# A change to a kernel

A Trainium2 kernel in raw Bass. Each change is traced through the code before it is run; then its result is given, and at the end why.

## The inputs

The reference program's inputs, by name, type and shape:

~~~text
x: float32 [2, 1024, 256]
ctx_512: float32 [2, 77, 128]
g_xattn: float32 [2]
g_ffn: float32 [2]
L0_xattn_Wq: float32 [256, 256]
L0_xattn_bq: float32 [256]
L0_xattn_Wk: float32 [128, 256]
L0_xattn_bk: float32 [256]
L0_xattn_Wv: float32 [128, 256]
L0_xattn_bv: float32 [256]
L0_ffn_w1: float32 [256, 1024]
L0_ffn_b1: float32 [1024]
L0_ffn_w2: float32 [1024, 256]
L0_ffn_b2: float32 [256]
L1_xattn_Wq: float32 [256, 256]
L1_xattn_bq: float32 [256]
L1_xattn_Wk: float32 [128, 256]
L1_xattn_bk: float32 [256]
L1_xattn_Wv: float32 [128, 256]
L1_xattn_bv: float32 [256]
L1_xattn_Wo: float32 [256, 256]
L1_xattn_bo: float32 [256]
L1_ffn_wg: float32 [256, 8]
L1_ffn_w1: float32 [8, 256, 1024]
L1_ffn_b1: float32 [8, 1024]
L1_ffn_w2: float32 [8, 1024, 256]
L1_ffn_b2: float32 [8, 256]
~~~

## The kernel

This version passes the check below. Parts that the changes do not touch are left out, as marked.

~~~python
from contextlib import ExitStack
import concourse.bass as bass
from concourse import mybir
F32 = mybir.dt.float32
F32R = mybir.dt.float32r
BF16 = mybir.dt.bfloat16
I32 = mybir.dt.int32
U32 = mybir.dt.uint32
ALU = mybir.AluOpType
ACT = mybir.ActivationFunctionType
AX_X = mybir.AxisListType.X
P = 128
GRID8 = 1.5 * 2.0 ** 15
GRID2 = 1.5 * 2.0 ** 21
GRID0 = 1.5 * 2.0 ** 23
STEP = 0.25
# ... lines 17 to 22 stand in the diff
def flamingo_gated_two_layers(nc, x, ctx_512, g_xattn, g_ffn,
                              Wq0, bq0, Wk0, bk0, Wv0, bv0, w1_0, b1_0, w2_0, b2_0,
                              Wq1, bq1, Wk1, bk1, Wv1, bv1, Wo1, bo1, wg, w1, b1, w2, b2, out):
    B, S, D = x.shape
    KEYS, CD = ctx_512.shape[1:]
    FF = w1_0.shape[1]
    NE = wg.shape[1]
    TOK = B * S
    NT = TOK // P
    NC = NT // 4
    KD = D // P
    PAIRS = FF // (2 * P)
    HEADS, HD = 16, D // 16
    HH = HEADS // KD
    HK = HH * KEYS
    KJ = -(-HK // P)
    CAP = 2 * TOK // NE
    SLOT_TILES = NE * CAP // P
    KP = KEYS + 1
    NB_PAIRS = NC * PAIRS
# ... lines 43 to 47 left out
    normed_rows = nc.dram_tensor("normed_rows", [TOK, D], F32).ap()
    normed_tiles = normed_rows.rearrange("(t p) d -> p t d", p=P)
    with ExitStack() as ctx:
        def sb(name, shape, dt=F32):
            return ctx.enter_context(nc.sbuf_tensor(name, shape, dt))
        def sem(name):
            return ctx.enter_context(nc.semaphore(name))
        xr = sb("residual", [P, NT, D])
# ... lines 56 to 58 left out
        xn = sb("xn", [P, 2, 4, D])
# ... lines 60 to 63 left out
        tmp = sb("tmp", [P, 8192])
        kv = sb("kv", [P, 2 * 2 * HK])
        Vblk = sb("Vblk", [P, KJ, 4, P + HH])
# ... lines 67 to 70 left out
        wg_hi = sb("wg_hi", [P, KD, NE], F32R)
        wg_lo = sb("wg_lo", [P, KD, NE], F32R)
# ... lines 73 to 76 left out
        ident = sb("ident", [P, P])
# ... lines 78 to 81 left out
        tg = sb("tg", [P, 4])
        minus_half = sb("minus_half", [P, 4])
        st = sb("st", [P, 2, 4, 6])
# ... lines 85 to 87 left out
        slot_gate = sb("slot_gate", [P, SLOT_TILES])
        src_idx = sb("src_idx", [P, SLOT_TILES], I32)
        dst_idx = sb("dst_idx", [P, SLOT_TILES], I32)
        small = sb("small", [P, 64])
        PS = ctx.enter_context(nc.psum_tensor("PS", [P, 8, 512], F32))
        B1_0, B1, BK0, BQ0, BQ1, BK1 = 0, 8, 8 + 8 * NE, 10 + 8 * NE, 12 + 8 * NE, 14 + 8 * NE
        def view(a, *shape):
            n = 1
            for s in shape:
                n *= s
            v = tmp[:, a:a + n]
            names = " ".join(f"d{i}" for i in range(len(shape)))
            if len(shape) == 1:
                return v
            return v.rearrange(f"p ({names}) -> p {names}", **{f"d{i}": s for i, s in enumerate(shape)})
# ... lines 103 to 136 left out
        aB = view(0, 2, 2, 512)
        kB = view(2048, 2, 2, 512)
# ... lines 139 to 181 stand in the diff
        tD = view(4096, 4, D)
        T = PS[:, 0:2, :]
        H = PS[:, 2:6, :].rearrange("p (s f) n -> p s f n", s=2)
        O = PS[:, 6:8, :].rearrange("p b (t d) -> p (b t) d", d=D)
        SA = PS[:, 2, 0:4 * KP].rearrange("p (t n) -> p t n", t=4)
# ... lines 187 to 192 stand in the diff
        x_loaded = [sem(f"x_loaded{c}") for c in range(NC)]
        setup_loaded = sem("setup_loaded")
# ... lines 195 to 207 left out
        xn_ready = sem("xn_ready")
        xn_saved = [sem(f"xn_saved{s}") for s in range(2)]
        tr_ready = sem("tr_ready")
        xhi_ready = sem("xhi_ready")
        xlo_ready = sem("xlo_ready")
# ... lines 213 to 227 left out
        hT_used = sem("hT_used")
# ... lines 229 to 233 left out
        q_copied = sem("q_copied")
        c_scores = sem("c_scores")
        c_shift = sem("c_shift")
        c_exp = sem("c_exp")
# ... lines 238 to 240 left out
        c_copB = sem("c_copB")
        c_pv = sem("c_pv")
        c_conc = sem("c_conc")
        c_ctr = sem("c_ctr")
        c_ctcopied = sem("c_ctcopied")
        c_wo = sem("c_wo")
# ... lines 247 to 253 stand in the diff
        rt_hot = sem("rt_hot")
        rt_slots = sem("rt_slots")
# ... lines 256 to 265 stand in the diff
            elif stage == 1:
                eng.wait_ge(x1_ready, 4 * (c + 1))
            elif stage == 2:
                eng.wait_ge(x2_ready, c + 1)
# ... lines 270 to 276 stand in the diff
                eng.wait_ge(hid_ready, PAIRS * (c + 1))
# ... lines 278 to 284 stand in the diff
        N_SETUP = 18
        @block.sync
        def _(sp):
            def load(dst, src):
                sp.dma_start(dst, src).then_inc(setup_loaded, 16)
            sp.dma_start(xr[:, 0:4, :], xf[:, 0:4, :]).then_inc(x_loaded[0], 16)
# ... lines 291 to 308 left out
            sp.dma_start(wo[:, :, :], Wo1.rearrange("(k p) e -> p k e", p=P)).then_inc(late_loaded, 16)
            sp.dma_start(b2_bc[:, :], b2_0.partition_broadcast(P)).then_inc(late_loaded, 16)
            sp.dma_start(bo_bc[:, :], bo1.partition_broadcast(P)).then_inc(late_loaded, 16)
            def load_unit(u):
                p = u % PAIRS
                a, b = (w1_0, w2_0) if u < PAIRS else (w1[u // PAIRS - 1], w2[u // PAIRS - 1])
                if u >= 2:
                    sp.wait_ge(w_hi_ready, u - 1)
                    sp.wait_ge(w_lo_ready, u - 1)
                dst = w_raw[:, u % 2, :, :, :]
                sp.dma_start(dst[:, 0, :, :],
                             a.rearrange("(k p) f -> p k f", p=P)[:, :, 256 * p:256 * p + 256]
                             ).then_inc(raw_loaded[u % 2], 16)
# ... lines 322 to 338 stand in the diff
        def _(pool):
            def link(ins, n=[0]):
                n[0] += 1
                ins.then_inc(pool_chain, 1)
                pool.wait_ge(pool_chain, n[0])
            pool.memset(minus_half[:, :], -0.5).then_inc(consts_made, 1)
            link(pool.memset(ident[:, :], 0.0))
            pool.affine_select(out=ident[:, :], in_=ident[:, :], compare_op=ALU.not_equal, fill=1.0,
                               base=0, pattern=[[-1, P]], channel_multiplier=1).then_inc(consts_made, 1)
            pool.memset(ones_row[:, :], 1.0).then_inc(consts_made, 1)
            link(pool.memset(headmask, 1.0))
            link(pool.affine_select(out=headmask, in_=headmask, compare_op=ALU.is_ge, fill=0.0,
                                    base=0, pattern=[[-HD, HH]], channel_multiplier=1))
            pool.affine_select(out=headmask, in_=headmask, compare_op=ALU.is_ge, fill=0.0,
                               base=HD - 1, pattern=[[HD, HH]], channel_multiplier=-1).then_inc(consts_made, 1)
            link(pool.memset(rowmask, 1.0))
            link(pool.affine_select(out=rowmask, in_=rowmask, compare_op=ALU.is_ge, fill=0.0,
                                    base=0, pattern=[[P, KJ], [-KEYS, HH]], channel_multiplier=1))
            pool.affine_select(out=rowmask, in_=rowmask, compare_op=ALU.is_ge, fill=0.0,
                               base=KEYS - 1, pattern=[[-P, KJ], [KEYS, HH]],
                               channel_multiplier=-1).then_inc(consts_made, 1)
            pool.memset(ones_bf[:, :], 1.0).then_inc(consts_made, 1)
            link(pool.memset(tri[:, :], 1.0))
            pool.affine_select(out=tri[:, :], in_=tri[:, :], compare_op=ALU.is_ge, fill=0.0,
                               base=-1, pattern=[[1, P]], channel_multiplier=-1).then_inc(consts_made, 1)
            pool.wait_ge(consts_made, 7)
            def power(r):
                pool.wait_ge(var_ready, r + 1)
                pool.tensor_tensor(rstd[:, r % 2, :], ve[:, r % 2, :], minus_half[:, :],
                                   ALU.pow).then_inc(rstd_ready, 1)
            def low_parts(u):
                pool.wait_ge(w_hi_ready, u + 1)
                pool.tensor_tensor(w_lo[:, u % RING, :, :, :].rearrange("p a b c -> p (a b c)"),
                                   w_raw[:, u % 2, :, :, :].rearrange("p a b c -> p (a b c)"),
                                   w_hi[:, u % RING, :, :, :].rearrange("p a b c -> p (a b c)").bitcast(F32),
                                   ALU.subtract).then_inc(w_lo_ready, 1)
# ... lines 375 to 378 left out
            for g in range(NB_PAIRS + 1):
                if g < NB_PAIRS:
                    pool.wait_ge(gelu_ready, 2 * (g + 1))
                    pool.tensor_tensor(g1B[:, g % 2, :, :], g0B[:, g % 2, :, :], g1B[:, g % 2, :, :],
                                       ALU.subtract).then_inc(slope_ready, 1)
                    if g % PAIRS == 1:
                        power(NC + g // PAIRS + 1)
                if g >= 1:
                    k = g - 1
                    pool.wait_ge(hhi_ready, k + 1)
                    if k >= 4:
# ... lines 390 to 414 stand in the diff
                    pool.indirect_dma_start(xn[:, e % 2, j, :], None, normed_rows,
                                            bass.IndirectOffsetOnAxis(ap=src_idx[:, a:a + 1].bitcast(U32), axis=0),
                                            bounds_check=TOK - 1, oob_is_err=False).then_inc(gathered[e % 2], 16)
# ... lines 418 to 437 left out
        def _(act):
            def link(ins, n=[0]):
                n[0] += 1
                ins.then_inc(act_chain, 1)
                act.wait_ge(act_chain, n[0])
            def x_hi(r):
                act.wait_ge(tr_ready, r + 1)
                if r >= 2:
                    round_used(act, r - 2)
                act.activation(xT_hi[:, r % 2, :, :], T, ACT.Copy).then_inc(xhi_ready, 1)
            def high_parts(u):
                act.wait_ge(raw_loaded[u % 2], 32 * (u // 2 + 1))
                if u >= RING:
                    v = u - RING
                    last = NB_PAIRS if v < PAIRS else NB_PAIRS + v - PAIRS + 1
                    act.wait_ge(hT_used, last)
                if u == RING - 1:
                    act.wait_ge(a_scores, NC)
                act.activation(w_hi[:, u % RING, :, :, :].rearrange("p a b c -> p (a b c)"),
                               w_raw[:, u % 2, :, :, :].rearrange("p a b c -> p (a b c)"),
                               ACT.Copy).then_inc(w_hi_ready, 1)
# ... lines 459 to 470 left out
            for g in range(NB_PAIRS + 1):
# ... lines 472 to 481 left out
                if g >= 1:
                    k = g - 1
                    act.wait_ge(quant_ready, k + 1)
                    if k >= 4:
                        act.wait_ge(hT_used, k - 3)
                    act.activation(hT_hi[:, k % 4, :, :], kB[:, k % 2, :, :], ACT.Copy).then_inc(hhi_ready, 1)
            for t in range(NT + 2):
                if t < NT and t % 4 == 0:
                    act.wait_ge(q_ready, t // 4 + 1)
                    for m in range(KD):
                        act.activation(qT[:, m, :], T[:, m, :], ACT.Identity,
                                       bias=biasT[:, BQ1 + m:BQ1 + m + 1]).then_inc(q_copied, 1)
# ... lines 494 to 525 stand in the diff
            for G in range(NE * PAIRS):
                e, p = divmod(G, PAIRS)
                act.wait_ge(hid_ready, NB_PAIRS + G + 1)
                if G >= 2:
                    act.wait_ge(hlo_ready, NB_PAIRS + G - 1)
# ... lines 531 to 540 left out
        def _(dve):
            def link(ins, n=[0]):
                n[0] += 1
# ... lines 544 to 554 stand in the diff
                link(ins)
                dve.tensor_scalar(ve[:, r % 2, :], mv[:, r % 2, :, 1], LN_EPS, None, ALU.add).then_inc(var_ready, 1)
            def apply(r):
# ... lines 558 to 567 stand in the diff
            def x_lo(r):
                dve.wait_ge(xhi_ready, r + 1)
                dve.tensor_tensor(xT_lo[:, r % 2, :, :], T, xT_hi[:, r % 2, :, :].bitcast(F32),
                                  ALU.subtract).then_inc(xlo_ready, 1)
# ... lines 572 to 696 left out
            def shift(t):
# ... lines 698 to 711 left out
            def normalise(s):
                dve.wait_ge(c_pv, s + 1)
                pv = PV.rearrange("p (m n) -> p m n", m=2)
                rc = recC[:, s % 2, :].rearrange("p (m h) -> p m h", m=2)
                if s >= 2:
                    dve.wait_ge(c_ctr, s - 1)
                link(dve.reciprocal(rc, pv[:, :, P:P + HH]))
                dve.tensor_tensor(conc[:, s % 2, :].rearrange("p (m h d) -> p m h d", m=2, h=HH),
                                  pv[:, :, 0:P].rearrange("p m (h d) -> p m h d", h=HH),
                                  bcast(rc.unsqueeze(3), [P, 2, HH, HD]), ALU.mult).then_inc(c_conc, 1)
            def heads_residual(s):
                dve.wait_ge(c_wo, s + 1)
                y = yC[:, s % 2, :]
                dve.tensor_tensor(y, AT1[:, 256:512], bo_bc[:, :], ALU.add).then_inc(c_wofree, 1)
# ... lines 726 to 789 stand in the diff
                                        notfirst.rearrange("p e s -> p (e s)"), tile_count, 0.0,
                                        ALU.mult, ALU.add))
            link(dve.tensor_tensor(posall.rearrange("p e k t -> p (e k t)"),
                                   incl.rearrange("p e k t -> p (e k t)"), tile_count, ALU.subtract))
# ... lines 794 to 799 left out
            link(dve.scalar_tensor_tensor(out=bl, in0=al, scalar=-float(P), in1=posk, op0=ALU.mult, op1=ALU.add))
            ixf2 = ixf.rearrange("p k t -> p (k t)")
            link(dve.scalar_tensor_tensor(out=al, in0=ixf2, scalar=float(CAP // P), in1=al,
# ... lines 803 to 830 stand in the diff
                dve.wait_ge(hT_used, k - 3)
                dve.tensor_copy(hT_hi[:, k % 4, :, :], gD[:, G % 2, :, :]).then_inc(hhi_ready, 1)
                dve.wait_ge(hhi_ready, k + 1)
                dve.tensor_tensor(hT_lo[:, k % 4, :, :], gD[:, G % 2, :, :],
                                  hT_hi[:, k % 4, :, :].bitcast(F32), ALU.subtract).then_inc(hlo_ready, 1)
            def low_parts(u):
                dve.wait_ge(w_hi_ready, u + 1)
                dve.tensor_tensor(w_lo[:, u % RING, :, :, :].rearrange("p a b c -> p (a b c)"),
                                  w_raw[:, u % 2, :, :, :].rearrange("p a b c -> p (a b c)"),
# ... lines 840 to 845 stand in the diff
                dve.wait_ge(o_free, NC + e + 1)
                if e >= 2:
# ... lines 848 to 864 left out
        def _(pe):
            def split_mm(o, lhs, rhs, start, stop, skip=False):
                (lh, ll), (rh, rl) = lhs, rhs
                pe.matmul(o, lh, rh, start=start, stop=False, skip_group_check=skip)
                pe.matmul(o, lh, rl, start=False, stop=False, skip_group_check=skip)
                return pe.matmul(o, ll, rh, start=False, stop=stop, skip_group_check=skip)
            def transpose_x(r):
                if r < 4 * NC:
                    pe.wait_ge(xn_ready, r + 1)
# ... lines 874 to 889 stand in the diff
            for b in range(2):
                pe.transpose(PS[:, 2, KEYS * b:KEYS * (b + 1)], ctx_sb[0:KEYS, b, :], ident[0:KEYS, 0:KEYS])
            pe.transpose(PS[:, 2, 256:256 + NBR], bias_rows[0:NBR, :], ident[0:NBR, 0:NBR])
# ... lines 893 to 952 left out
            def hidden(g):
                r = NC + g // PAIRS if g < NB_PAIRS else 4 * NC + (g - NB_PAIRS) // PAIRS
                u = unit_of(g)
                pe.wait_ge(xlo_ready, r + 1)
                pe.wait_ge(w_lo_ready, u + 1)
                if 2 <= g < NB_PAIRS:
# ... lines 959 to 964 stand in the diff
                    for k in range(KD):
                        w = [a[:, u % RING, 0, k, P * f:P * f + P] for a in (w_hi, w_lo)]
                        ins = split_mm(H[:, g % 2, f, :], w, xT(r, k), k == 0, k == KD - 1)
                ins.then_inc(hid_ready, 1)
            def project(g):
# ... lines 970 to 974 left out
                elif p == 0:
                    pe.wait_ge(x1_ready, NT)
# ... lines 977 to 983 left out
                ins.then_inc(hT_used, 1)
            for g in range(NB_PAIRS + LAG):
# ... lines 986 to 989 left out
                if g >= LAG:
# ... lines 991 to 1007 stand in the diff
                        pe.wait_ge(o_free, NC)
                    else:
                        pe.wait_ge(c_shift, t)
                    for m, a, z, bank, col in score_pieces():
# ... lines 1012 to 1019 stand in the diff
                    e = eC[:, s % 2, :, :].rearrange("p h k -> p (h k)")
                    def turn(jj, dst):
                        m, j = divmod(jj, KJ)
                        n = min(P, HK - j * P)
                        return pe.transpose(dst[0:n, :], e[:, m * HK + j * P:m * HK + j * P + n], ident[:, :])
                    pe.wait_ge(c_exp, s + 1)
# ... lines 1026 to 1039 left out
                    if s >= 1:
                        pe.wait_ge(c_conc, s)
                    pv = PV.rearrange("p (m n) -> p m n", m=2)
                    for q, jj in enumerate(ORDER):
                        if q == 4:
# ... lines 1045 to 1089 stand in the diff
            for G in range(NE * PAIRS + LAG):
                if G < NE * PAIRS:
                    hidden(NB_PAIRS + G)
# ... lines 1093 to 1116 left out
~~~

## The check

Each version is built for the chip and then run in the instruction-level simulator with its race detector on. The run must end, and the outputs must be finite and agree with the reference within bounds. A version can fail by a data race, a semaphore race, a deadlock, NaN or inf, wrong values, a read of memory that it has not written, or a refusal by the build. The simulator fills memory that was never written with NaN and refuses most reads of bytes that still belong to an earlier tile.

## Change 1, to the kernel above

~~~diff
--- before.py
+++ after.py
@@ -17,6 +17,8 @@
 LN_EPS = 1e-5
 GATE_EPS = 1e-9
 ORDER = [0, 1, 2, 3, 5, 6, 7, 8, 4, 9]
+ROUNDS = ([(0, c) for c in range(4)] + [(1, c) for c in range(4)]
+          + [(2, 0), (2, 1), (2, 2), (3, 0), (2, 3), (3, 1), (3, 2), (3, 3)])
 LAG = 3
 def bcast(ap, shape):
     return ap.to_broadcast(shape)
@@ -139,43 +141,52 @@
         g0B = view(4096, 2, 2, 512)
         g1B = view(6144, 2, 2, 512)
         eC = view(0, 2, HEADS, KEYS)
-        eT = view(2464, 2, 2 * KJ, P)
+        eT = view(2464, 2 * KJ, P)
         qT = view(5024, KD, 512)
         conc = view(6048, 2, D)
         concT = view(6560, 2, KD, P)
         yC = view(7072, 2, D)
         nmaxC = view(7584, 2, HEADS)
         recC = view(7616, 2, HEADS)
+        lgT = view(7648, 512)
         Kblk = kv[:, :].rearrange("p (a b n) -> p a b n", a=2, b=2)
-        onehotB = view(0, 32, P)
-        onehotA = view(4096, 32, 32)
-        sel = view(5120, 32, 2, 32)
-        r_at = [7168]
-        def small_take(n):
-            v = tmp[:, r_at[0]:r_at[0] + n]
+        r_at = [3744]
+        def small_take(*shape):
+            n = 1
+            for d in shape:
+                n *= d
+            v = view(r_at[0], *shape)
             r_at[0] += n
-            assert r_at[0] <= 8192
             return v
-        logits = small_take(NT * NE).rearrange("p (t e) -> p t e", t=NT)
-        top = small_take(NT * NE).rearrange("p (t e) -> p t e", t=NT)
-        topi = small_take(NT * NE).rearrange("p (t e) -> p t e", t=NT)
-        gval = small_take(32).rearrange("p (k t) -> p k t", k=2)
-        ixf = small_take(32).rearrange("p (k t) -> p k t", k=2)
+        logits = small_take(NT, NE)
+        top = small_take(NT, NE)
+        topi = small_take(NT, NE)
+        elog = small_take(NT, NE)
+        gval = small_take(2, NT)
+        ixf = small_take(2, NT)
+        scr_idx = small_take(2, 32)
+        notfirst = small_take(NE, 2 * NT)
         posk = small_take(32)
         al = small_take(32)
-        bl = small_take(32)
-        scr_idx = small_take(64).rearrange("p (a n) -> p a n", a=2)
+        bl = small_take(16).bitcast(BF16)
         iota_e = small_take(NE)
         iota_a = small_take(32)
-        iota_b = small_take(P)
-        idp1 = small_take(NT)
+        iota_b = small_take(P // 2).bitcast(BF16)
+        part1 = small_take(1)
+        tile_no = small_take(NT)
         sume = small_take(NT)
-        maskf = view(0, NE, 2, NT)
-        incl = view(256, NE, 2, NT)
-        notfirst = view(512, NE, 2 * NT)
-        posall = view(768, NE, 2, NT)
-        elog = view(1024, NT, NE)
-        mask_bf = ctx.enter_context(nc.sbuf_tensor("mask_bf", [P, NE, 2, NT], BF16))
+        mask_bf = small_take(NE * NT).bitcast(BF16).rearrange("p (e k t) -> p e k t", e=NE, k=2)
+        assert r_at[0] <= 5024
+        r_at[0] = 0
+        maskf = small_take(NE, 2, NT)
+        incl = small_take(NE, 2, NT)
+        posall = small_take(NE, 2, NT)
+        gleft = small_take(2, NT)
+        gate_bf = small_take(3 * NT).bitcast(BF16).rearrange("p (a k t) -> p a k t", a=3, k=2)
+        onehotB = view(5120, 2048).bitcast(BF16).rearrange("p (q n) -> p q n", q=32)
+        sel_tok = view(7168, 1024).bitcast(BF16).rearrange("p (q a n) -> p q a n", q=32, a=2)
+        sel_gate = view(2048, 1536).bitcast(BF16).rearrange("p (q a n) -> p q a n", q=32, a=3)
+        onehotA = view(1024, 32, 32)
         b2e_bc = kv[:, 0:NE * D].rearrange("p (e d) -> p e d", e=NE)
         gD = view(0, 2, 2, 512)
         yD = view(2048, 2, 4, D)
@@ -187,6 +198,7 @@
         ATA = PS[:, 3, :]
         SC = PS[:, 2:5, :]
         AT0, AT1, PV = PS[:, 5, :], PS[:, 6, :], PS[:, 7, 0:2 * (P + HH)]
+        LG = PS[:, 1, 0:4 * NE].rearrange("p (t e) -> p t e", t=4)
         def score_pieces():
             return [(0, 0, 6 * KEYS, 0, 0), (0, 6 * KEYS, HK, 1, 0),
                     (1, 0, 4 * KEYS, 1, 2 * KEYS), (1, 4 * KEYS, HK, 2, 0)]
@@ -247,7 +259,10 @@
         c_wofree = sem("c_wofree")
         x3_ready = sem("x3_ready")
         out_init = sem("out_init")
+        lgT_ready = sem("lgT_ready")
+        lgT_copied = sem("lgT_copied")
         lg_ready = sem("lg_ready")
+        lg_copied = sem("lg_copied")
         rt_in = sem("rt_in")
         rt_exp = sem("rt_exp")
         rt_rank = sem("rt_rank")
@@ -256,10 +271,15 @@
         idx_ready = sem("idx_ready")
         b2e_loaded = sem("b2e_loaded")
         rt_consts = sem("rt_consts")
+        gates_read = sem("gates_read")
         gathered = [sem(f"gathered{s}") for s in range(2)]
         e_gelu = sem("e_gelu")
         y_ready = sem("y_ready")
         added = sem("added")
+        def round_of(stage, c):
+            return ROUNDS.index((stage, c))
+        def saves_before(r):
+            return sum(1 for q in range(r % 2, r, 2) if ROUNDS[q][0] == 3)
         def x_ready(eng, stage, c):
             if stage == 0:
                 eng.wait_ge(x_loaded[c], 16)
@@ -270,7 +290,7 @@
             else:
                 eng.wait_ge(x3_ready, 4 * (c + 1))
         def round_used(eng, r):
-            s, c = divmod(r, NC)
+            s, c = ROUNDS[r] if r < 4 * NC else (4, 0)
             if s == 0:
                 eng.wait_ge(a_scores, c + 1)
             elif s == 1:
@@ -278,7 +298,7 @@
             elif s == 2:
                 eng.wait_ge(q_ready, c + 1)
             elif s == 3:
-                eng.wait_ge(lg_ready, c + 1)
+                eng.wait_ge(lgT_ready, c + 1)
             else:
                 eng.wait_ge(hid_ready, NB_PAIRS + PAIRS * (r - 4 * NC + 1))
         block = ctx.enter_context(nc.Block())
@@ -322,17 +342,24 @@
                 sp.dma_start(dst[:, 1, :, :],
                              b[256 * p:256 * p + 256, :].rearrange("(f p) d -> p f d", p=P)
                              ).then_inc(raw_loaded[u % 2], 16)
-            for u in range(3 * PAIRS):
-                load_unit(u)
-            for c in range(NC):
+            def save(c):
                 sp.wait_ge(x3_ready, 4 * (c + 1))
                 sp.dma_start(out_tiles[:, 4 * c:4 * c + 4, :], xr[:, 4 * c:4 * c + 4, :]).then_inc(out_init, 16)
-                sp.wait_ge(xn_ready, 3 * NC + c + 1)
-                sp.dma_start(normed_tiles[:, 4 * c:4 * c + 4, :], xn[:, c % 2, :, :]).then_inc(xn_saved[c % 2], 16)
-                if c == NC - 1:
-                    sp.wait_ge(c_scores, NT)
-                    sp.dma_start(b2e_bc, b2.rearrange("e d -> (e d)").partition_broadcast(P)
-                                 .rearrange("p (e d) -> p e d", e=NE)).then_inc(b2e_loaded, 16)
+                r = round_of(3, c)
+                sp.wait_ge(xn_ready, r + 1)
+                sp.dma_start(normed_tiles[:, 4 * c:4 * c + 4, :], xn[:, r % 2, :, :]).then_inc(xn_saved[r % 2], 16)
+            for u in range(2 * PAIRS + 1):
+                load_unit(u)
+            save(0)
+            load_unit(2 * PAIRS + 1)
+            load_unit(2 * PAIRS + 2)
+            save(1)
+            load_unit(2 * PAIRS + 3)
+            save(2)
+            sp.wait_ge(c_scores, NT)
+            sp.dma_start(b2e_bc, b2.rearrange("e d -> (e d)").partition_broadcast(P)
+                         .rearrange("p (e d) -> p e d", e=NE)).then_inc(b2e_loaded, 16)
+            save(3)
             for u in range(3 * PAIRS, (NE + 1) * PAIRS):
                 load_unit(u)
         @block.gpsimd
@@ -390,25 +417,28 @@
                         pool.wait_ge(hT_used, k - 3)
                     pool.tensor_tensor(hT_lo[:, k % 4, :, :], kB[:, k % 2, :, :],
                                        hT_hi[:, k % 4, :, :].bitcast(F32), ALU.subtract).then_inc(hlo_ready, 1)
-            for c in range(NC):
-                low_parts(PAIRS + 2 * c)
-                power(2 * NC + c + 1)
-                low_parts(PAIRS + 2 * c + 1)
-            pool.wait_ge(x3_ready, 4 * NC)
+            pool.wait_ge(hT_used, NB_PAIRS)
             flag = dict(allow_small_or_imprecise_dtypes=True)
             pool.iota(iota_e, pattern=[[1, NE]], base=0, channel_multiplier=0, **flag).then_inc(rt_consts, 1)
             pool.iota(iota_a, pattern=[[1, 32]], base=0, channel_multiplier=0, **flag).then_inc(rt_consts, 1)
             pool.iota(iota_b, pattern=[[1, P]], base=0, channel_multiplier=0, **flag).then_inc(rt_consts, 1)
-            pool.iota(idp1, pattern=[[P, NT]], base=1, channel_multiplier=1, **flag).then_inc(rt_consts, 1)
+            pool.iota(part1, pattern=[[1, 1]], base=1, channel_multiplier=1, **flag).then_inc(rt_consts, 1)
+            pool.iota(tile_no, pattern=[[1, NT]], base=0, channel_multiplier=0, **flag).then_inc(rt_consts, 1)
             link(pool.memset(notfirst, 1.0))
             pool.memset(notfirst[:, :, 0:1], 0.0).then_inc(rt_consts, 1)
-            for c in range(1, NC):
-                power(3 * NC + c)
+            for c in range(NC):
+                if c + 1 < NC:
+                    power(round_of(2, c + 1))
+                low_parts(PAIRS + 2 * c)
+                if c >= 1:
+                    power(round_of(3, c - 1))
+                low_parts(PAIRS + 2 * c + 1)
+            power(round_of(3, NC - 1))
             def gather(e):
                 if e == 0:
                     pool.wait_ge(idx_ready, 1)
-                    for saved in xn_saved:
-                        pool.wait_ge(saved, 16 * (NC // 2))
+                    for q, saved in enumerate(xn_saved):
+                        pool.wait_ge(saved, 16 * saves_before(4 * NC + q))
                 pool.wait_ge(tr_ready, 4 * NC + e - 1)
                 for j in range(4):
                     a = 4 * e + j
@@ -494,32 +524,33 @@
                 if 1 <= t <= NT:
                     s = t - 1
                     act.wait_ge(c_trA, 2 * s + 1)
-                    if s >= 2:
-                        act.wait_ge(c_pv, s - 1)
-                    act.activation(eT[:, s % 2, 0:4, :], AT0.rearrange("p (j n) -> p j n", j=4),
+                    if s >= 1:
+                        act.wait_ge(c_pv, s)
+                    act.activation(eT[:, 0:4, :], AT0.rearrange("p (j n) -> p j n", j=4),
                                    ACT.Copy).then_inc(c_copA, 1)
                     act.wait_ge(c_trB, s + 1)
-                    act.activation(eT[:, s % 2, 4:8, :], AT1.rearrange("p (j n) -> p j n", j=4),
+                    act.activation(eT[:, 4:8, :], AT1.rearrange("p (j n) -> p j n", j=4),
                                    ACT.Copy).then_inc(c_copB, 1)
                     act.wait_ge(c_trA, 2 * s + 2)
                     n = HK - (KJ - 1) * P
-                    act.activation(eT[0:n, s % 2, 8:10, :], AT0[0:n, 0:2 * P].rearrange("p (j n) -> p j n", j=2),
+                    act.activation(eT[0:n, 8:10, :], AT0[0:n, 0:2 * P].rearrange("p (j n) -> p j n", j=2),
                                    ACT.Copy).then_inc(c_copA, 1)
-                if t < NT:
-                    act.wait_ge(c_shift, t + 1)
-                    act.activation(eC[:, t % 2, :, :], eC[:, t % 2, :, :], ACT.Exp, scale=HD ** -0.5
-                                   ).then_inc(c_exp, 1)
-                    if t % 4 == 2:
-                        x_hi(2 * NC + t // 4 + 1)
-                    if t % 2 == 1:
-                        high_parts(PAIRS + t // 2)
                 if t >= 2:
                     s = t - 2
                     act.wait_ge(c_ctr, s + 1)
                     act.activation(concT[:, s % 2, :, :], AT1[:, 0:256].rearrange("p (k n) -> p k n", k=2),
                                    ACT.Copy).then_inc(c_ctcopied, 1)
-            for c in range(1, NC):
-                x_hi(3 * NC + c)
+                if t < NT and t % 4 == 2 and t // 4 + 1 < NC:
+                    x_hi(round_of(2, t // 4 + 1))
+                if t < NT and t % 4 == 3 and t // 4 >= 1:
+                    x_hi(round_of(3, t // 4 - 1))
+                if t < NT:
+                    act.wait_ge(c_shift, t + 1)
+                    act.activation(eC[:, t % 2, :, :], eC[:, t % 2, :, :], ACT.Exp, scale=HD ** -0.5
+                                   ).then_inc(c_exp, 1)
+                    if t % 2 == 1:
+                        high_parts(PAIRS + t // 2)
+            x_hi(round_of(3, NC - 1))
             act.wait_ge(rt_in, 1)
             act.activation(elog, elog, ACT.Exp).then_inc(rt_exp, 1)
             x_hi(4 * NC)
@@ -544,11 +575,12 @@
                 ins.then_inc(dve_chain, 1)
                 dve.wait_ge(dve_chain, n[0])
             def stats(r):
-                x_ready(dve, r // NC, r % NC)
+                stage, c = ROUNDS[r]
+                x_ready(dve, stage, c)
                 if r >= 2:
                     dve.wait_ge(rstd_ready, r - 1)
                 for i in range(4):
-                    ins = dve.bn_stats(st[:, r % 2, i, :], xr[:, 4 * (r % NC) + i, :])
+                    ins = dve.bn_stats(st[:, r % 2, i, :], xr[:, 4 * c + i, :])
                 link(ins)
                 for i in range(4):
                     ins = dve.bn_aggr(mv[:, r % 2, i, :], st[:, r % 2, i, :])
@@ -558,10 +590,10 @@
                 dve.wait_ge(rstd_ready, r + 1)
                 if r >= 2:
                     dve.wait_ge(tr_ready, r - 1)
-                if r >= 3 * NC + 2:
-                    dve.wait_ge(xn_saved[r % 2], 16 * ((r - 3 * NC) // 2))
+                if saves_before(r):
+                    dve.wait_ge(xn_saved[r % 2], 16 * saves_before(r))
                 for i in range(4):
-                    ins = dve.tensor_scalar(xn[:, r % 2, i, :], xr[:, 4 * (r % NC) + i, :],
+                    ins = dve.tensor_scalar(xn[:, r % 2, i, :], xr[:, 4 * ROUNDS[r][1] + i, :],
                                             mv[:, r % 2, i, 0:1], rstd[:, r % 2, i:i + 1],
                                             ALU.subtract, ALU.mult)
                 ins.then_inc(xn_ready, 1)
@@ -726,64 +758,65 @@
                 dve.wait_ge(c_wofree, s + 1)
                 dve.scalar_tensor_tensor(out=xr[:, s, :], in0=y, scalar=tg[:, 1:2], in1=xr[:, s, :],
                                          op0=ALU.mult, op1=ALU.add).then_inc(x3_ready, 1)
-            for t in range(NT + 2):
-                if t < NT:
-                    r = 2 * NC + t // 4 + 1
-                    shift(t)
-                    if t % 4 == 0:
-                        stats(r)
-                    if t % 4 == 1:
-                        apply(r)
-                if 1 <= t <= NT:
-                    normalise(t - 1)
-                if t >= 2:
-                    heads_residual(t - 2)
-                if t < NT and t % 4 == 2:
-                    x_lo(r)
+            def copy_logits(c):
+                dve.wait_ge(lgT_ready, c + 1)
+                if c >= 1:
+                    dve.wait_ge(lg_ready, c)
+                dve.tensor_copy(lgT[0:NE, :], T[0:NE, 0, :]).then_inc(lgT_copied, 1)
+            def take_logits(c):
+                dve.wait_ge(lg_ready, c + 1)
+                dve.tensor_copy(logits[:, 4 * c:4 * c + 4, :], LG).then_inc(lg_copied, 1)
             def top_two(c):
-                dve.wait_ge(lg_ready, c + 1)
-                link(dve.tensor_copy(logits[:, 4 * c:4 * c + 4, :], PS[:, 7 - c, 0:32]
-                                     .rearrange("p (t e) -> p t e", t=4)))
+                here = slice(4 * c, 4 * c + 4)
+                dve.wait_ge(lg_copied, c + 1)
                 for t in range(4 * c, 4 * c + 4):
                     ins = dve.max(top[:, t, :], logits[:, t, :])
                 link(ins)
                 for t in range(4 * c, 4 * c + 4):
                     ins = dve.max_index(topi[:, t, :].bitcast(U32), top[:, t, :], logits[:, t, :])
                 link(ins)
-            for c in range(NC):
-                if c + 1 < NC:
-                    stats(3 * NC + c + 1)
-                    apply(3 * NC + c + 1)
-                top_two(c)
-                if c + 1 < NC:
-                    x_lo(3 * NC + c + 1)
-            dve.wait_ge(rt_consts, 5)
-            m1 = top[:, :, 0:1]
-            dve.tensor_tensor(elog, logits, bcast(m1, [P, NT, NE]), ALU.subtract).then_inc(rt_in, 1)
-            dve.wait_ge(rt_in, 1)
-            for k in range(2):
-                ins = dve.tensor_copy(ixf[:, k, :], topi[:, :, k].bitcast(U32))
-            link(ins)
-            for k in range(2):
-                ins = dve.tensor_tensor(mask_bf[:, :, k, :].rearrange("p e t -> p t e"),
-                                        bcast(ixf[:, k, :].unsqueeze(2), [P, NT, NE]),
-                                        bcast(iota_e.unsqueeze(1), [P, NT, NE]), ALU.is_equal)
-            ins.then_inc(rt_rank, 1)
-            dve.wait_ge(rt_rank, 1)
-            dve.wait_ge(rt_exp, 1)
-            link(dve.tensor_reduce(sume, elog, AX_X, ALU.add))
-            link(dve.reciprocal(sume, sume))
-            link(dve.tensor_tensor(elog, elog, bcast(sume.unsqueeze(2), [P, NT, NE]), ALU.mult))
-            for k in range(2):
-                m = mask_bf[:, :, k, :].rearrange("p e t -> p t e")
-                link(dve.tensor_tensor(maskf.rearrange("p e k t -> p k t e")[:, k, :, :], elog, m, ALU.mult))
-                link(dve.tensor_reduce(gval[:, k, :], maskf.rearrange("p e k t -> p k t e")[:, k, :, :],
-                                       AX_X, ALU.add))
-            link(dve.tensor_tensor(sume, gval[:, 0, :], gval[:, 1, :], ALU.add))
-            link(dve.tensor_scalar(sume, sume, GATE_EPS, None, ALU.max))
-            link(dve.reciprocal(sume, sume))
-            link(dve.tensor_tensor(gval, gval, bcast(sume.unsqueeze(1), [P, 2, NT]), ALU.mult))
-            link(dve.tensor_scalar(gval, gval, tg[:, 3:4], None, ALU.mult))
+                link(dve.tensor_copy(ixf[:, :, here], topi[:, here, 0:2].bitcast(U32).rearrange("p t k -> p k t")))
+                if c == 0:
+                    dve.wait_ge(rt_consts, 6)
+                for k in range(2):
+                    ins = dve.tensor_tensor(mask_bf[:, :, k, here].rearrange("p e t -> p t e"),
+                                            bcast(ixf[:, k, here].unsqueeze(2), [P, 4, NE]),
+                                            bcast(iota_e.unsqueeze(1), [P, 4, NE]), ALU.is_equal)
+                return ins
+            for t in range(NT + 2):
+                c = t // 4
+                if t < NT:
+                    shift(t)
+                    if t % 4 == 1 and c + 1 < NC:
+                        apply(round_of(2, c + 1))
+                    if t % 4 == 2 and c + 1 < NC:
+                        x_lo(round_of(2, c + 1))
+                    if t % 4 == 3 and c >= 1:
+                        x_lo(round_of(3, c - 1))
+                if t % 4 == 0 and c >= 2:
+                    copy_logits(c - 2)
+                if 1 <= t <= NT:
+                    normalise(t - 1)
+                if t % 4 == 1 and c >= 2:
+                    take_logits(c - 2)
+                if t >= 2:
+                    heads_residual(t - 2)
+                if t % 4 == 1 and c >= 1:
+                    stats(round_of(3, c - 1))
+                    if c >= 2:
+                        link(top_two(c - 2))
+                if t < NT:
+                    if t % 4 == 0 and c + 1 < NC:
+                        stats(round_of(2, c + 1))
+                    if t % 4 == 2 and c >= 1:
+                        apply(round_of(3, c - 1))
+            r = round_of(3, NC - 1)
+            apply(r)
+            x_lo(r)
+            copy_logits(NC - 1)
+            take_logits(NC - 1)
+            top_two(NC - 1).then_inc(rt_rank, 1)
+            dve.tensor_tensor(elog, logits, bcast(top[:, :, 0:1], [P, NT, NE]), ALU.subtract).then_inc(rt_in, 1)
             dve.wait_ge(rt_rank, 2)
             tile_count = PS[:, 5, 256:512]
             link(dve.tensor_tensor_scan(incl.rearrange("p e k t -> p (e k t)"),
@@ -803,28 +836,56 @@
                                           op0=ALU.mult, op1=ALU.add))
             link(dve.tensor_scalar(posk, posk, float(CAP), 1000.0, ALU.is_ge, ALU.mult))
             link(dve.tensor_tensor(al, al, posk, ALU.add))
+            dve.tensor_tensor(onehotB[:, 0:8, :], bcast(bl[:, 0:8].unsqueeze(2), [P, 8, P]),
+                              bcast(iota_b.unsqueeze(1), [P, 8, P]), ALU.is_equal).then_inc(rt_hot, 1)
             link(dve.tensor_tensor(onehotA, bcast(al.unsqueeze(2), [P, 32, 32]),
                                    bcast(iota_a.unsqueeze(1), [P, 32, 32]), ALU.is_equal))
+            dve.tensor_scalar(sel_tok[:, :, 0, :], onehotA, part1, None, ALU.mult)
             for k in range(2):
-                dve.tensor_tensor(sel[:, 16 * k:16 * k + 16, 0, :], onehotA[:, 16 * k:16 * k + 16, :],
-                                  bcast(idp1.unsqueeze(2), [P, NT, 32]), ALU.mult)
-                ins = dve.tensor_tensor(sel[:, 16 * k:16 * k + 16, 1, :], onehotA[:, 16 * k:16 * k + 16, :],
-                                        bcast(gval[:, k, :].unsqueeze(2), [P, NT, 32]), ALU.mult)
-            link(ins)
-            for q in range(4):
+                ins = dve.tensor_tensor(sel_tok[:, 16 * k:16 * k + 16, 1, :], onehotA[:, 16 * k:16 * k + 16, :],
+                                        bcast(tile_no.unsqueeze(2), [P, NT, 32]), ALU.mult)
+            ins.then_inc(rt_hot, 1)
+            for q in range(1, 4):
                 dve.tensor_tensor(onehotB[:, 8 * q:8 * q + 8, :],
                                   bcast(bl[:, 8 * q:8 * q + 8].unsqueeze(2), [P, 8, P]),
                                   bcast(iota_b.unsqueeze(1), [P, 8, P]), ALU.is_equal).then_inc(rt_hot, 1)
+            dve.wait_ge(rt_exp, 1)
+            link(dve.tensor_reduce(sume, elog, AX_X, ALU.add))
+            link(dve.reciprocal(sume, sume))
+            link(dve.tensor_tensor(elog, elog, bcast(sume.unsqueeze(2), [P, NT, NE]), ALU.mult))
             dve.wait_ge(rt_slots, 1)
-            tok1 = PS[:, 4, 0:32]
-            dve.tensor_copy(slot_gate[:, :], PS[:, 4, 32:64])
-            link(dve.tensor_scalar(scr_idx[:, 0, :], tok1, 1.0, -1.0, ALU.max, ALU.add))
-            link(dve.tensor_scalar(scr_idx[:, 1, :], tok1, 0.0, 2.0 * TOK, ALU.is_equal, ALU.mult))
-            dve.tensor_copy(src_idx[:, :], scr_idx[:, 0, :])
+            link(dve.tensor_copy(posk, PS[:, 4, 0:32]))
+            link(dve.scalar_tensor_tensor(out=posk, in0=PS[:, 4, 32:64], scalar=float(P), in1=posk,
+                                          op0=ALU.mult, op1=ALU.add))
+            link(dve.tensor_scalar(scr_idx[:, 0, :], posk, 1.0, -1.0, ALU.max, ALU.add))
+            dve.tensor_copy(src_idx[:, :], scr_idx[:, 0, :]).then_inc(idx_ready, 1)
+            link(dve.tensor_scalar(scr_idx[:, 1, :], posk, 0.0, 2.0 * TOK, ALU.is_equal, ALU.mult))
             dve.tensor_tensor(dst_idx[:, :], scr_idx[:, 0, :], scr_idx[:, 1, :], ALU.add).then_inc(idx_ready, 1)
-            dve.wait_ge(idx_ready, 1)
+            for k in range(2):
+                m = mask_bf[:, :, k, :].rearrange("p e t -> p t e")
+                link(dve.tensor_tensor(maskf.rearrange("p e k t -> p k t e")[:, k, :, :], elog, m, ALU.mult))
+                link(dve.tensor_reduce(gval[:, k, :], maskf.rearrange("p e k t -> p k t e")[:, k, :, :],
+                                       AX_X, ALU.add))
+            link(dve.tensor_tensor(sume, gval[:, 0, :], gval[:, 1, :], ALU.add))
+            link(dve.tensor_scalar(sume, sume, GATE_EPS, None, ALU.max))
+            link(dve.reciprocal(sume, sume))
+            link(dve.tensor_tensor(gval, gval, bcast(sume.unsqueeze(1), [P, 2, NT]), ALU.mult))
+            link(dve.tensor_scalar(gval, gval, tg[:, 3:4], None, ALU.mult))
+            link(dve.tensor_copy(gate_bf[:, 0, :, :], gval))
+            link(dve.tensor_tensor(gleft, gval, gate_bf[:, 0, :, :], ALU.subtract))
+            link(dve.tensor_copy(gate_bf[:, 1, :, :], gleft))
+            link(dve.tensor_tensor(gleft, gleft, gate_bf[:, 1, :, :], ALU.subtract))
+            link(dve.tensor_copy(gate_bf[:, 2, :, :], gleft))
+            for a in range(3):
+                ins = dve.tensor_tensor(sel_gate[:, :, a, :], onehotA,
+                                        bcast(gate_bf[:, a, :, :].rearrange("p k t -> p (k t)").unsqueeze(2),
+                                              [P, 32, 32]), ALU.mult)
+            ins.then_inc(rt_hot, 1)
+            dve.wait_ge(rt_slots, 2)
+            link(dve.tensor_copy(slot_gate[:, :], PS[:, 5, 64:96]))
+            link(dve.tensor_tensor(slot_gate[:, :], slot_gate[:, :], PS[:, 5, 32:64], ALU.add))
+            dve.tensor_tensor(slot_gate[:, :], slot_gate[:, :], PS[:, 5, 0:32], ALU.add).then_inc(gates_read, 1)
             x_lo(4 * NC)
-            dve.wait_ge(b2e_loaded, 16)
             def split_hidden(G):
                 k = NB_PAIRS + G
                 dve.wait_ge(e_gelu, 2 * (G + 1))
@@ -840,6 +901,8 @@
                                   w_hi[:, u % RING, :, :, :].rearrange("p a b c -> p (a b c)").bitcast(F32),
                                   ALU.subtract).then_inc(w_lo_ready, 1)
             def expert_out(e):
+                if e == 0:
+                    dve.wait_ge(b2e_loaded, 16)
                 dve.wait_ge(hT_used, NB_PAIRS + PAIRS * (e + 1))
                 dve.tensor_tensor(tD, O, bcast(b2e_bc[:, e, :].unsqueeze(1), [P, 4, D]),
                                   ALU.add).then_inc(o_free, 1)
@@ -874,16 +937,23 @@
                 else:
                     e = r - 4 * NC
                     pe.wait_ge(gathered[e % 2], 64 * (e // 2 + 1))
-                if r >= 1:
-                    pe.wait_ge(xlo_ready, r)
-                if r > 2 * NC and r < 4 * NC:
-                    pe.wait_ge(q_copied, KD * min(NC, r - 2 * NC))
+                T_free(r)
                 for i in range(4):
                     for k in range(KD):
                         ins = pe.transpose(T[:, k, P * i:P * i + P], xn[:, r % 2, i, P * k:P * k + P], ident[:, :])
                 ins.then_inc(tr_ready, 1)
             def xT(r, k, a=0, n=512):
                 return xT_hi[:, r % 2, k, a:a + n], xT_lo[:, r % 2, k, a:a + n]
+            queries, logit_chunks, logit_rows = [0], [0], [0]
+            def T_free(r):
+                if r >= 1:
+                    pe.wait_ge(xlo_ready, r)
+                if queries[0]:
+                    pe.wait_ge(q_copied, KD * queries[0])
+                if logit_chunks[0]:
+                    pe.wait_ge(lgT_copied, logit_chunks[0])
+                if logit_rows[0]:
+                    pe.wait_ge(lg_copied, logit_rows[0])
             pe.wait_ge(consts_made, 3)
             transpose_x(0)
             pe.wait_ge(setup_loaded, 16 * N_SETUP)
@@ -959,6 +1029,8 @@
                     pe.wait_ge(pre_ready, 2 * (g - 1))
                 elif g == 0:
                     pe.wait_ge(val_copied, KJ)
+                elif g == NB_PAIRS + 1:
+                    pe.wait_ge(gates_read, 1)
                 elif g >= NB_PAIRS + 2:
                     pe.wait_ge(e_gelu, 2 * (g - NB_PAIRS - 1))
                 for f in range(2):
@@ -991,17 +1063,41 @@
                     project(g - LAG)
             pe.wait_ge(setup_sbuf, 9)
             pe.wait_ge(late_loaded, 48)
+            def logits_columns(c):
+                r = round_of(3, c)
+                pe.wait_ge(xlo_ready, r + 1)
+                T_free(0)
+                for k in range(KD):
+                    ins = split_mm(T[0:NE, 0, :], (wg_hi[:, k, :], wg_lo[:, k, :]), xT(r, k), k == 0, k == KD - 1)
+                ins.then_inc(lgT_ready, 1)
+                logit_chunks[0] += 1
+            def logits_rows(c):
+                pe.wait_ge(lgT_copied, c + 1)
+                for i in range(4):
+                    ins = pe.transpose(LG[:, i, :], lgT[0:NE, P * i:P * i + P], ident[0:NE, 0:NE])
+                ins.then_inc(lg_ready, 1)
+                logit_rows[0] += 1
+            def turn_heads(s):
+                pe.wait_ge(c_conc, s + 1)
+                pe.wait_ge(c_copB, min(s + 2, NT))
+                for k in range(KD):
+                    ins = pe.transpose(AT1[:, P * k:P * k + P], conc[:, s % 2, P * k:P * k + P], ident[:, :])
+                ins.then_inc(c_ctr, 1)
             for t in range(NT + 2):
+                c = t // 4
                 if t < NT:
-                    c = t // 4
                     b = c // (NC // 2)
                     if t % 4 == 0:
-                        pe.wait_ge(xlo_ready, 2 * NC + c + 1)
+                        pe.wait_ge(xlo_ready, round_of(2, c) + 1)
+                        if c >= 2:
+                            pe.wait_ge(xlo_ready, round_of(3, c - 2) + 1)
+                        T_free(0)
                         for m in range(KD):
                             for k in range(KD):
                                 w = [a[:, k, P * m:P * m + P] for a in (wq_hi, wq_lo)]
-                                ins = split_mm(T[:, m, :], w, xT(2 * NC + c, k), k == 0, k == KD - 1)
+                                ins = split_mm(T[:, m, :], w, xT(round_of(2, c), k), k == 0, k == KD - 1)
                         ins.then_inc(q_ready, 1)
+                        queries[0] += 1
                     pe.wait_ge(q_copied, KD * (c + 1))
                     if t == 0:
                         pe.wait_ge(pre_ready, 2 * NB_PAIRS)
@@ -1012,8 +1108,14 @@
                         ins = pe.matmul(SC[:, bank, col:col + z - a], qT[:, m, P * (t % 4):P * (t % 4) + P],
                                         Kblk[:, m, b, a:z], start=True, stop=True)
                     ins.then_inc(c_scores, 1)
-                    if t % 4 == 2:
-                        transpose_x(2 * NC + c + 1)
+                    if t % 4 == 2 and c + 1 < NC:
+                        transpose_x(round_of(2, c + 1))
+                    if t % 4 == 3 and c >= 1:
+                        transpose_x(round_of(3, c - 1))
+                if t % 4 == 0 and c >= 2:
+                    logits_columns(c - 2)
+                if t % 4 == 1 and c >= 2:
+                    logits_rows(c - 2)
                 if 1 <= t <= NT:
                     s = t - 1
                     b = s // (NT // 2)
@@ -1045,45 +1147,38 @@
                             pe.wait_ge(c_copB, s + 1)
                         if q == 8:
                             pe.wait_ge(c_copA, 2 * s + 2)
+                            if t >= 2:
+                                turn_heads(t - 2)
                         m, j = divmod(jj, KJ)
                         n = min(P, HK - j * P)
-                        ins = pe.matmul(pv[:, m, :], eT[0:n, s % 2, q, :], Vblk[0:n, j, 2 * b + m, :],
+                        ins = pe.matmul(pv[:, m, :], eT[0:n, q, :], Vblk[0:n, j, 2 * b + m, :],
                                         start=(q == 0), stop=(q == 2 * KJ - 1), skip_group_check=True)
                     ins.then_inc(c_pv, 1)
+                if t > NT:
+                    turn_heads(t - 2)
                 if t >= 2:
                     s = t - 2
-                    pe.wait_ge(c_conc, s + 1)
-                    pe.wait_ge(c_copB, min(s + 2, NT))
-                    if s >= 1:
-                        pe.wait_ge(c_wofree, s)
-                    for k in range(KD):
-                        ins = pe.transpose(AT1[:, P * k:P * k + P], conc[:, s % 2, P * k:P * k + P], ident[:, :])
-                    ins.then_inc(c_ctr, 1)
                     pe.wait_ge(c_ctcopied, s + 1)
                     for k in range(KD):
                         ins = pe.matmul(AT1[:, 256:512], concT[:, s % 2, k, :], wo[:, k, :],
                                         start=(k == 0), stop=(k == KD - 1))
                     ins.then_inc(c_wo, 1)
-            for c in range(NC):
-                if c + 1 < NC:
-                    transpose_x(3 * NC + c + 1)
-                pe.wait_ge(xlo_ready, 3 * NC + c + 1)
-                if c == 0:
-                    pe.wait_ge(c_conc, NT)
-                for i in range(4):
-                    o = PS[:, 7 - c, NE * i:NE * i + NE]
-                    for k in range(KD):
-                        ins = split_mm(o, xT(3 * NC + c, k, P * i, P), (wg_hi[:, k, :], wg_lo[:, k, :]),
-                                       k == 0, k == KD - 1)
-                ins.then_inc(lg_ready, 1)
+            transpose_x(round_of(3, NC - 1))
+            logits_columns(NC - 1)
+            logits_rows(NC - 1)
             pe.wait_ge(rt_rank, 1)
             pe.wait_ge(consts_made, 7)
             marks = mask_bf[:, :, :, :].rearrange("p e k t -> p (e k t)")
             pe.matmul(PS[:, 5, 0:256], tri[:, :], marks, start=True, stop=True)
             pe.matmul(PS[:, 5, 256:512], ones_bf[:, :], marks, start=True, stop=True).then_inc(rt_rank, 1)
             for q in range(32):
-                pe.wait_ge(rt_hot, q // 8 + 1)
-                ins = pe.matmul(PS[:, 4, 0:64], onehotB[:, q, :], sel[:, q, :, :].rearrange("p a n -> p (a n)"),
+                pe.wait_ge(rt_hot, q // 8 + 2)
+                ins = pe.matmul(PS[:, 4, 0:64], onehotB[:, q, :], sel_tok[:, q, :, :].rearrange("p a n -> p (a n)"),
+                                start=(q == 0), stop=(q == 31))
+            ins.then_inc(rt_slots, 1)
+            pe.wait_ge(rt_hot, 6)
+            for q in range(32):
+                ins = pe.matmul(PS[:, 5, 0:96], onehotB[:, q, :], sel_gate[:, q, :, :].rearrange("p a n -> p (a n)"),
                                 start=(q == 0), stop=(q == 31))
             ins.then_inc(rt_slots, 1)
             transpose_x(4 * NC)
~~~

### Trace

1. Hunks in diff order.
- ROUNDS replaces r//NC; indices are (2,0)=8, (2,1)=9, (2,2)=10, (3,0)=11, (2,3)=12, (3,1)=13, (3,2)=14, (3,3)=15.
- tmp views: eT single-slot, lgT, router scratch at 3744, bf16 one-hots.
- LG in PSUM bank 1; semaphores lgT_ready, lgT_copied, lg_copied, gates_read; `round_used` follows ROUNDS.
- SP: `save(c)` interleaved with unit loads.
- Pool: iotas earlier, power/low_parts reordered, gather counts from `saves_before`.
- ACT: eT waits, x_hi places, concT copy before Exp.
- DVE: logits, top-two and stage-3 norms inside the t loop; new router tail.
- PE: `T_free`, `logits_columns`, `logits_rows`, `turn_heads` moved into the PV loop, two slot matmul groups.

2. Space. Names and sizes give KEYS=77, D=256, KD=2, NT=16, NE=8, NC=4, PAIRS=4. eT ends at 2464+1280=3744. Scratch: four 128s reach 4256; gval, ixf 4320; scr_idx 4384; notfirst 4640; posk, al 4704; bl 4720; iotas 4824; part1, tile_no, sume 4857; mask_bf 4985. The assert allows 5024. lgT ends at 8160 of 8192. onehotB 5120–7168, sel_tok 7168–8192, onehotA 1024–2048, sel_gate 2048–3584, gate_bf ends at 848. The views fit and do not overlap one another where both live.

3. Do the early iotas overwrite live data in g0B? `pool.wait_ge(hT_used, NB_PAIRS)` requires all 16 projections, whose hT operands came from kB, itself made after g0B was used. For that buffer it closes. Any other tmp use in the dense residual lies in lines left out.

4. Round order. DVE stats: r=9 at t=0, 10 at t=4, 11 at t=5, 12 at t=8, 13 at t=9, 14 at t=13, 15 at t=17. Pool powers: 9, 10, 11, 12, 13, 14, 15. PE transposes: t=2, 6, 7, 10, 11, 15, end. x_hi and x_lo use the same sequence. Counts agree with indices.

5. Could SP and Pool block each other? load_unit(8) needs unit 6, whose high part is at ACT t=5. save(0) needs xn_ready 12, apply(11) at DVE t=6, which needs power(11) after low_parts(6). apply(13) at t=10 needs xn_saved[1]>=16 from save(0), issued after load_unit(8), which does not need t=10. load_unit(9) serves ACT t=11, load_unit(11) serves t=15 after save(1) at xn_ready 14. No cycle appears.

6. xn reuse: saves_before(13)=1, (15)=2, (16)=1, (17)=3. Rounds 11, 13, 15 save from slot 1 and 14 from slot 0, so gather's 16 and 48 are exact. Each later slot-1 save follows an apply that waited for the earlier one.

7. T and LG. At t=8 queries fill T, then `logits_columns(0)` takes bank 0 after q_copied 6; DVE copies it to lgT; t=9 transposes into bank 1 after lgT_copied 1. transpose_x(12) at t=10 waits `lgT_copied` 1 and `lg_copied` 1 through T_free. copy_logits(1) waits lg_ready 1 before overwriting lgT. These banks are ordered.

8. eT with one slot: ACT for s waits `c_pv` s, thus PV(s-1) has finished reading. The first trip s=0 has nothing before it.

9. Router tail. rt_hot counts: first onehotB 1, sel_tok 2, three onehotB groups 3–5, sel_gate 6; PE waits q//8+2 = 2..5, then 6. Bank 5's gate matmul follows DVE's use of tile_count. hidden(17) takes banks 4–5 after gates_read. dst_idx is idx_ready's second increment, while gather needs only src_idx, the first; the scatter's wait is in lines left out. Token ids are formed from 1..128 and 0..15, small integers, then combined in fp32.

10. Removed PE wait: before `turn_heads` the old code had `if s >= 1: pe.wait_ge(c_wofree, s)`. The new function keeps only `pe.wait_ge(c_conc, s + 1)` and `pe.wait_ge(c_copB, min(s + 2, NT))`. AT1 is bank 6. Its columns 256:512 hold the output projection, read by DVE in `dve.tensor_tensor(y, AT1[:, 256:512], bo_bc[:, :], ALU.add).then_inc(c_wofree, 1)`. Does something else cover the lost wait?

11. For t up to 16, the B turn rewrites all of AT1 before turn_heads. Whether it waits on c_wofree is in lines 1026–1039, left out; it could cover those trips. For t=17 that whole `1 <= t <= NT` block is skipped, and every PE line on the path is printed.

12. The last trip by hand. PE at t=16 ends with the wo matmul for s=14, c_wo 15. PE at t=17: no scores; logits_rows(2) waits lgT_copied 3; `if t > NT: turn_heads(t - 2)` runs s=15, waiting c_conc 16 and c_copB 16. It writes AT1[:,0:256]; after c_ctcopied 16 it writes AT1[:,256:512].
DVE at t=16 runs copy_logits(2) (lgT_copied 3), normalise(15) (c_conc 16), and only then heads_residual(14), which waits c_wo 15 and reads AT1[:,256:512]. Both DVE semaphores that PE waits for are therefore raised before that read begins.

13. Could ACT carry the order? Its concT copy for s=15 waits c_ctr 16 from PE; c_copB 16 comes from the B turn's copy. Neither follows c_wofree 15. take_logits(2) does follow the read on DVE, but PE waits for lg_copied 3 only after the loop, first in T_free of transpose_x(15). So nothing orders DVE's read for s=14 with PE's transposes into the same bank, nor with the next wo matmul over the very same bytes. The Trainium skill's PSUM page says TensorE writes and VectorE accesses to one bank and quadrant need a semaphore even at different columns, as hardware does not arbitrate. Both accesses cover all partitions.

14. Weighing. Layout, counts, SP order and router one-hots hold on the printed lines. The certain gap is c_wofree at t=17: its old value 15 was the only order between that read and PE's next writes to bank 6. The race detector should report it, on the bytes or on the bank, before any value comparison. The hidden lines could at most protect trips up to 16. The forecast is a data race.

Verdict before the run: it fails with a data race (chance of passing: 7 in 100).

### Result

The version failed with a data race.

~~~text
PsumBankConflict: PSUM bank conflict (core 0): DVE READ(PS) and the earlier PE WRITE(PS) both use PSUM bank 6, partitions 0-31, and nothing orders them: the earlier instruction is PE instruction #1393 and engine DVE is only synchronized with PE instructions through #1387.
Prior Instruction I-4452 :  PE Matmult out=[dt.float32@PS_set+3200:[[4096, 128], [1, 128]]] in=[dt.float32@ident_set:[[128, 128], [1, 128]], dt.float32@tmp_set+6432:[[8192, 128], [1, 128]]] start_tensor_calc=True stop_tensor_calc=True is_transpose=True tile_size=(128, 128) tile_position=(0, 0)  update:S[c_ctr]++1
Current Instruction I-2260 : DVE TensorTensor wait:S[c_wo]>=15 out=[dt.float32@tmp_set+7072:[[8192, 128], [1, 256]]] in=[dt.float32@PS_set+3328:[[4096, 128], [1, 256]], dt.float32@bo_bc_set:[[256, 128], [1, 256]]] op=AluOpType.add  update:S[c_wofree]++1
~~~

## Trying a fix

Steps 10 to 13 found it: PE #1393, reading `conc` at tmp+6432, is the `turn_heads(15)` transpose; I-2260, waiting c_wo>=15, is `heads_residual(14)` reading bank 6. The dropped `c_wofree` wait must return inside `turn_heads`, before its first write.

~~~diff
--- before.py
+++ after.py
@@ -1081,4 +1081,6 @@
                 pe.wait_ge(c_conc, s + 1)
                 pe.wait_ge(c_copB, min(s + 2, NT))
+                if s >= 1:
+                    pe.wait_ge(c_wofree, s)
                 for k in range(KD):
                     ins = pe.transpose(AT1[:, P * k:P * k + P], conc[:, s % 2, P * k:P * k + P], ident[:, :])
~~~

At t=17 the wait asks for c_wofree 15, raised by DVE's read for s=14, so both later bank 6 writes follow it. That read runs in DVE trip 16 and needs only PE work through trip 16, so no cycle arises. The router tail had not been shown by the run; its rt_hot counts, bank 4 and 5 order and views hold on printed lines, leaving hidden lines as the risk. Chance of passing: 87 in 100.

The patched version passed the check.

The patched version passed, so with the wait present nothing else was reported through the router tail; it was not run on a chip. The patch cures the fault by restoring the order itself. It gives up the overlap of the t=17 transposes with DVE's read for s=14. The forecast left hidden lines open as a risk. The wait need not stand inside `turn_heads`, as the try says it must: placed just before the call under `if t > NT:` it would order the reported pair too. No hunk was tested alone.

## Why change 1 failed

The rule comes from the Trainium skill's PSUM page: TensorE and VectorE accesses to one bank and quadrant must be ordered, even at disjoint columns. Before the change, `if s >= 1: pe.wait_ge(c_wofree, s)` put the transposes of `conc` after DVE's previous read of bank 6 on every trip from s=1, including the one that skips the `1 <= t <= NT` block. A run on a chip can go wrong: by that page the hardware does not arbitrate, and overlap raises `PSUM_COLLISION` with mostly wrong read data. No chip run is shown.

The trace in hindsight. Step 12 decided it, with step 13 excluding ACT and `lg_copied` as substitutes.

Step 11 rested on left-out lines for trips up to t=16. The first reported pair is s=14 against s=15, so cover of earlier trips is likely but not shown. Step 9's scatter wait and step 3's other uses of `tmp` also rest on left-out lines. The patched version, which adds only the `c_wofree` wait, raised no check error over them; that settles nothing about a chip.

To carry over. When instructions move, list every wait of the old block and test each dropped one on every trip, also where a surrounding block is skipped. For PSUM, check other engines' reads and writes of the same bank and quadrant, not just of the columns written.
